# A change to a kernel

A Trainium2 kernel in Tile for eight cores. Each change is traced through the code before it is run; then its result is given, and at the end why.

## The inputs

From the reference program:

~~~python
kernel_name = 'mk_xattn_ffn_d1_seqx_r4_1ec210'
~~~

The reference program's inputs, by name, type and shape, before any split over the cores:

~~~text
x: bfloat16 [4, 512, 512]
ctx_512: bfloat16 [4, 1601, 128]
L0_xattn_Wq: bfloat16 [2048, 512]
L0_xattn_w_kc_q: bfloat16 [16, 128, 384]
L0_xattn_w_kc_kv: bfloat16 [16, 128, 128]
L0_xattn_W_qr: bfloat16 [16, 384, 64]
L0_xattn_W_kr: bfloat16 [16, 128, 64]
L0_xattn_Wo: bfloat16 [512, 2048]
L0_ffn_router_w: bfloat16 [512, 8]
L0_ffn_router_b: bfloat16 [8]
L0_ffn_expert_w: bfloat16 [8, 512, 512]
L0_ffn_expert_b: bfloat16 [8, 512]
L0_ffn_proj_w: bfloat16 [512, 512]
L0_ffn_proj_b: bfloat16 [512]
L0_ffn_norm_w: bfloat16 [512]
~~~

## The kernel

This version passes the check below. Parts that the changes do not touch are left out, as marked.

~~~python
from contextlib import ExitStack
import ml_dtypes
import numpy as np
import concourse.bass as bass
from concourse import mybir
from concourse.replica_groups import get_cc_xor_peer_info
BF = mybir.dt.bfloat16
F32 = mybir.dt.float32
U32 = mybir.dt.uint32
I32 = mybir.dt.int32
ACT = mybir.ActivationFunctionType
ALU = mybir.AluOpType
PSUM = bass.MemoryType.PSUM
H, KD, DC, CQ, R = 16, 128, 128, 384, 64
D, L, E = 512, 1601, 8
NT = 13
Z_MIN, Z_MAX = 1e-25, 1e30
LAST = L - 12 * 128
def input_shard_spec():
    return {}
def _tables():
    bf = ml_dtypes.bfloat16
    inv = (1.0 / 10000.0 ** (np.arange(0, CQ, 2, dtype=np.float32) / CQ)).astype(np.float32)
# ... lines 24 to 26 left out
    half = CQ // 2
    sgn = np.concatenate([sin[:, half:], -sin[:, :half]], axis=1)
    qt = np.stack([cos.T.reshape(128, 3, 512), sgn.T.reshape(128, 3, 512)], axis=2)
    inv = (1.0 / 10000.0 ** (np.arange(0, DC, 2, dtype=np.float32) / DC)).astype(np.float32)
    f = np.arange(NT * 128, dtype=np.float32)[:, None] * inv[None, :]
    sin = np.repeat(np.sin(f), 2, axis=-1)
    cos = np.repeat(np.cos(f), 2, axis=-1)
    ss = np.concatenate([-sin[:, : DC // 2], sin[:, DC // 2 :]], axis=1)
    head = np.stack([cos[:1536].reshape(128, 12, DC), ss[:1536].reshape(128, 12, DC)], axis=1)
# ... lines 36 to 41 left out
def _exact_path(tc, ins, outs, d):
# ... lines 43 to 46 left out
    with ExitStack() as st:
        c1 = st.enter_context(tc.tile_pool(name="xc", bufs=1))
        w = st.enter_context(tc.tile_pool(name="xw", bufs=1))
        ps = st.enter_context(tc.tile_pool(name="xps", bufs=2, space=PSUM))
        psc = st.enter_context(tc.tile_pool(name="xpsc", bufs=1, space=PSUM))
        def load(name, shape, src, dt=BF):
            t = c1.tile(shape, dt, name="x_" + name)
            nc.sync.dma_start(t[:], src)
            return t
        idb = load("idb", [128, 128], d["idb"][:, :])
        idf = load("idf", [128, 128], d["idf"][:, :], F32)
        iota = load("iota", [128, E], d["iota"][:, :], F32)
        ktab = load("ktab", [128, 2, NT, DC], d["ktab"][:, :, :, :])
# ... lines 60 to 62 left out
        rbb = load("rbb", [128, E], ins["L0_ffn_router_b"][:].unsqueeze(0).broadcast_to([128, E]))
        prb = load("prb", [128, D], ins["L0_ffn_proj_b"][:].unsqueeze(0).broadcast_to([128, D]))
        nwb = load("nwb", [128, D], ins["L0_ffn_norm_w"][:].unsqueeze(0).broadcast_to([128, D]))
# ... lines 66 to 75 left out
        def rstd(var, eps):
            ve = w.tile([128, 1], F32, name="x_ve")
            nc.vector.tensor_scalar(ve[:], var, eps, None, ALU.add)
            rs = w.tile([128, 1], F32, name="x_rs")
            nc.gpsimd.tensor_tensor(rs[:], ve[:], neghalf[:], ALU.pow)
            return rs
        def layernorm(src, dt, name):
            s6 = w.tile([128, 6], F32, name="x_s6")
            nc.vector.bn_stats(s6[:], src)
            mv = w.tile([128, 2], F32, name="x_mv")
            nc.vector.bn_aggr(mv[:], s6[:])
            rs = rstd(mv[:, 1:2], 1e-5)
            o = w.tile([128, D], dt, name=name)
            nc.vector.tensor_scalar(o[:], src, mv[:, 0:1], rs[:], ALU.subtract, ALU.mult)
# ... lines 90 to 101 left out
        with tc.For_i(0, 16, 1) as T:
            b = T // 4
            xt = w.tile([128, D], BF, name="x_xt")
            nc.sync.dma_start(xt[:], x_d[bass.ds(T * 128, 128), :])
            raw = w.tile([128, NT, DC], BF, name="x_raw")
            nc.sync.dma_start(
                raw[:, 0:12, :], ins["ctx_512"][bass.ds(b, 1), 0:1536, :].rearrange("b (p t) d -> p (b t) d", p=128)
            )
            nc.sync.dma_start(
                raw[0:LAST, 12, :], ins["ctx_512"][bass.ds(b, 1), 1536:L, :].rearrange("b l d -> (b l) d")
            )
            qt = w.tile([128, 3, 2, 128], BF, name="x_qt")
            nc.sync.dma_start(qt[:], d["qtab"][:, :, :, bass.ds((T % 4) * 128, 128)])
            xn = layernorm(xt[:], BF, "x_xn")
            xnT = transposed([xn[:, c * 128 : c * 128 + 128] for c in range(4)], idb, BF, "x_xnT")
            ra = w.tile([128, NT, DC], BF, name="x_ra")
            rb = w.tile([128, NT, DC], BF, name="x_rb")
            kv = w.tile([128, NT, DC], BF, name="x_kv")
            kvT = w.tile([128, NT * 128], BF, name="x_kvT")
            for p, t0, t1 in ((128, 0, 12), (LAST, 12, 13)):
                s = (slice(0, p), slice(t0, t1))
                nc.vector.tensor_tensor(ra[s], raw[s], ktab[0:p, 0, t0:t1, :], ALU.mult)
                nc.vector.tensor_tensor(
                    rb[0:p, t0:t1, 0:64], raw[0:p, t0:t1, 64:128], ktab[0:p, 1, t0:t1, 0:64], ALU.mult
                )
                nc.vector.tensor_tensor(
                    rb[0:p, t0:t1, 64:128], raw[0:p, t0:t1, 0:64], ktab[0:p, 1, t0:t1, 64:128], ALU.mult
                )
                nc.vector.tensor_tensor(kv[s], ra[s], rb[s], ALU.add)
            for t in range(NT):
                p = 128 if t < 12 else LAST
                pk = ps.tile([128, 128], BF, name="x_pk", tag="xp")
                nc.tensor.transpose(pk[:, 0:p], kv[0:p, t, :], idb[0:p, 0:p])
                nc.vector.tensor_copy(kvT[:, t * 128 : t * 128 + p], pk[:, 0:p])
            acc = w.tile([128, D], F32, name="x_acc")
            nc.gpsimd.tensor_copy(acc[:], xt[:])
            with tc.For_i(0, H, 1) as h:
                wq = w.tile([128, D], BF, name="x_wq")
                nc.sync.dma_start(wq[:], ins["L0_xattn_Wq"][bass.ds(h * 128, 128), :])
                wkq = w.tile([128, CQ], BF, name="x_wkq")
                nc.sync.dma_start(wkq[:], ins["L0_xattn_w_kc_q"][bass.ds(h, 1), :, :].rearrange("h k q -> (h k) q"))
                wr = w.tile([128, 2, 3 * R], BF, name="x_wr")
                wrv = ins["L0_xattn_W_qr"][bass.ds(h, 1), :, :].rearrange("h (p c) r -> p (h c r)", c=3)
# ... lines 145 to 147 left out
                wk = w.tile([128, R], BF, name="x_wk")
                nc.sync.dma_start(wk[:], ins["L0_xattn_W_kr"][bass.ds(h, 1), :, :].rearrange("h d r -> (h d) r"))
                wv = w.tile([128, DC], BF, name="x_wv")
                nc.sync.dma_start(wv[:], ins["L0_xattn_w_kc_kv"][bass.ds(h, 1), :, :].rearrange("h k d -> (h k) d"))
                wo = w.tile([128, 4, KD], BF, name="x_wo")
                nc.sync.dma_start(
                    wo[:], ins["L0_xattn_Wo"][:, bass.ds(h * 128, 128)].rearrange("(c p) k -> p c k", p=128)
                )
                wqT = transposed([wq[:, c * 128 : c * 128 + 128] for c in range(4)], idb, BF, "x_wqT")
                wkT = transposed([wk[:]], idb, BF, "x_wkT")
                wvT = transposed([wv[:]], idb, BF, "x_wvT")
                woT = transposed([wo[:, c, :] for c in range(4)], idb, BF, "x_woT")
                pq = ps.tile([128, 128], F32, name="x_pq", tag="xp")
                for c in range(4):
                    cs = slice(c * 128, c * 128 + 128)
                    nc.tensor.matmul(pq[:], wqT[:, cs], xnT[:, cs], start=c == 0, stop=c == 3)
                qT = w.tile([128, 128], BF, name="x_qT")
                nc.vector.tensor_copy(qT[:], pq[:])
                rp = w.tile([128, 3, 2, 128], BF, name="x_rp")
                for c in range(3):
                    pb = ps.tile([128, 128], F32, name="x_pb", tag="xp")
                    nc.tensor.matmul(pb[:], wkq[:, c::3], qT[:], start=True, stop=True)
                    qb = w.tile([128, 128], BF, name="x_qb")
                    nc.vector.tensor_copy(qb[:], pb[:])
                    nc.vector.tensor_tensor(
                        rp[:, c], qb[:].unsqueeze(1).broadcast_to([128, 2, 128]), qt[:, c], ALU.mult
                    )
                pr = ps.tile([128, 128], F32, name="x_pr", tag="xp")
                for n in range(6):
                    c, v = n // 2, n % 2
                    nc.tensor.matmul(pr[0:64], wr[:, v, c * R : c * R + R], rp[:, c, v], start=n == 0, stop=n == 5)
                qr = w.tile([128, 128], BF, name="x_qr")
                nc.vector.tensor_copy(qr[0:64], pr[0:64])
                pa = ps.tile([128, 128], F32, name="x_pa", tag="xp")
                nc.tensor.matmul(pa[:], wkT[0:64, 0:128], qr[0:64], start=True, stop=True)
                qa = w.tile([128, 128], BF, name="x_qa")
                nc.vector.tensor_copy(qa[:], pa[:])
                S = psc.tile([128, 2048], F32, name="x_S")
                for o in range(0, L, 512):
                    m = min(512, L - o)
                    nc.tensor.matmul(S[:, o : o + m], qa[:], kvT[:, o : o + m], start=True, stop=True)
# ... lines 189 to 196 left out
                nc.vector.tensor_scalar(Pn[:], P[:], rz[:], None, ALU.mult)
                PT = w.tile([128, NT, 128], BF, name="x_PT")
                for t in range(NT):
                    p = 128 if t < 12 else LAST
                    pp = ps.tile([128, 128], BF, name="x_pp", tag="xp")
                    nc.tensor.transpose(pp[0:p], Pn[:, t * 128 : t * 128 + p], idb[:])
                    nc.vector.tensor_copy(PT[0:p, t, :], pp[0:p])
                pc = ps.tile([128, 128], F32, name="x_pc", tag="xp")
                for t in range(NT):
                    p = 128 if t < 12 else LAST
                    nc.tensor.matmul(pc[:], kv[0:p, t, :], PT[0:p, t, :], start=t == 0, stop=t == NT - 1)
# ... lines 208 to 215 left out
                nc.vector.tensor_tensor(acc[:], acc[:], po[:], ALU.add)
# ... lines 217 to 224 left out
            nc.vector.tensor_tensor(lg[:], plg[:], rbb[:], ALU.add)
# ... lines 226 to 235 left out
            ds = w.tile([128, 1], F32, name="x_ds")
            nc.vector.tensor_scalar(ds[:], ed[:], 1.0, None, ALU.add)
            w1 = w.tile([128, 1], F32, name="x_w1")
            nc.vector.reciprocal(w1[:], ds[:])
            w2 = w.tile([128, 1], F32, name="x_w2")
            nc.vector.tensor_tensor(w2[:], ed[:], w1[:], ALU.mult)
            fw = w.tile([128, E], F32, name="x_fw")
            fw2 = w.tile([128, E], F32, name="x_fw2")
            nc.vector.tensor_scalar(fw[:], iota[:], i8f[:, 0:1], w1[:], ALU.is_equal, ALU.mult)
            nc.vector.tensor_scalar(fw2[:], iota[:], i8f[:, 1:2], w2[:], ALU.is_equal, ALU.mult)
            nc.vector.tensor_tensor(fw[:], fw[:], fw2[:], ALU.add)
            cb = w.tile([128, D], F32, name="x_cb")
            nc.gpsimd.memset(cb[:], 0.0)
            for e in range(E):
# ... lines 250 to 255 left out
                nc.vector.scalar_tensor_tensor(cb[:], sl[:], fw[:, e : e + 1], cb[:], ALU.mult, ALU.add)
            cbb = w.tile([128, D], BF, name="x_cbb")
            nc.vector.tensor_copy(cbb[:], cb[:])
            cbT = transposed([cbb[:, c * 128 : c * 128 + 128] for c in range(4)], idb, BF, "x_cbT")
# ... lines 260 to 263 left out
            nc.vector.tensor_tensor(y[:], py[:], xn2[:], ALU.add)
            nc.vector.tensor_tensor(y[:], y[:], prb[:], ALU.add)
# ... lines 266 to 269 left out
            nc.vector.tensor_scalar(ms[:], ss[:], 1.0 / D, None, ALU.mult)
            rr = rstd(ms[:], 1e-6)
            nc.vector.tensor_tensor(y[:], y[:], nwb[:], ALU.mult)
            o = w.tile([128, D], BF, name="x_o")
            nc.vector.scalar_tensor_tensor(o[:], y[:], rr[:], acc[:], ALU.mult, ALU.add)
            nc.sync.dma_start(out_d[bass.ds(T * 128, 128), :], o[:])
def kernel(tc, ins, outs):
    nc = tc.nc
    qt_np, kt_np, sel_np = _tables()
    qtab_d = nc.inline_tensor(qt_np, name="qtab")
    ktab_d = nc.inline_tensor(kt_np, name="ktab")
    sel_d = nc.inline_tensor(sel_np, name="bsel")
    idb_d = nc.inline_tensor(np.eye(128).astype(ml_dtypes.bfloat16), name="idb")
    idf_d = nc.inline_tensor(np.eye(128).astype(np.float32), name="idf")
    iota_d = nc.inline_tensor(np.tile(np.arange(E, dtype=np.float32), (128, 1)), name="iota")
    x_d = ins["x"][:, :, :].flatten_outer_dims()
    ctx_d = ins["ctx_512"]
    wq_d = ins["L0_xattn_Wq"]
    wkcq_d = ins["L0_xattn_w_kc_q"]
    wkckv_d = ins["L0_xattn_w_kc_kv"]
    wqr_v = ins["L0_xattn_W_qr"][:, :, :].rearrange("h (p c) r -> p h (c r)", c=3)
    wkr_d = ins["L0_xattn_W_kr"]
    wo_d = ins["L0_xattn_Wo"]
    ovw = outs[0][:, :, :].flatten_outer_dims().rearrange("(r t p) f -> t p r f", t=2, p=128)
    pid = nc.sync.partition_id()
    batch = pid // 2
    top = ExitStack()
    with top:
        const = top.enter_context(tc.tile_pool(name="const", bufs=1))
        work = top.enter_context(tc.tile_pool(name="work", bufs=2))
        pbuf = top.enter_context(tc.tile_pool(name="pbuf", bufs=2))
        ff = top.enter_context(tc.tile_pool(name="ff", bufs=1))
        at = top.enter_context(tc.tile_pool(name="at", bufs=2))
        stS = ExitStack()
        psS = stS.enter_context(tc.tile_pool(name="psS", bufs=2, space=PSUM, side="right"))
        psO = top.enter_context(tc.tile_pool(name="psO", bufs=2, space=PSUM))
        phP = ExitStack()
        psP = phP.enter_context(tc.tile_pool(name="psP", bufs=2, space=PSUM))
        pp = phP.enter_context(tc.tile_pool(name="pp", bufs=1))
        pw = phP.enter_context(tc.tile_pool(name="pw", bufs=2))
        x_t = const.tile([128, 2, D], BF, name="x_t")
        nc.sync.dma_start(x_t[:], x_d[bass.ds(pid * 256, 256), :].rearrange("(t p) n -> p t n", p=128))
        idb = const.tile([128, 128], BF, name="idb_t")
        nc.sync.dma_start(idb[:], idb_d[:, :])
        wkr = pp.tile([128, H, R], BF, name="wkr")
# ... lines 315 to 351 stand in the diff
        load_r(3)
        woT = const.tile([128, H, D], BF, name="woT")
        for g in range(4):
            nc.sync.dma_start_transpose(woT[:, 4 * g : 4 * g + 4, :], wo_d[:, g * 512 : g * 512 + 512])
        ew = ff.tile([128, E, 4, D], BF, name="ew")
        for e in range(E):
            nc.sync.dma_start(ew[:, e], ins["L0_ffn_expert_w"][e, :, :].rearrange("(c p) f -> p c f", p=128))
        pwt = ff.tile([128, 4, D], BF, name="pwt")
        nc.sync.dma_start(pwt[:], ins["L0_ffn_proj_w"][:, :].rearrange("(c p) f -> p c f", p=128))
        sel = ff.tile([128, E, 128], BF, name="sel")
        nc.sync.dma_start(sel[:], sel_d[:, :, :])
        eb = ff.tile([128, D], BF, name="eb")
        nc.gpsimd.memset(eb[:], 0.0)
        nc.sync.dma_start(eb[0:E], ins["L0_ffn_expert_b"][:, :])
        rwb = ff.tile([128, 4, E], BF, name="rwb")
        nc.sync.dma_start(rwb[:], ins["L0_ffn_router_w"][:, :].rearrange("(c p) e -> p c e", p=128))
        rbb = ff.tile([128, E], BF, name="rbb")
        nc.sync.dma_start(rbb[:], ins["L0_ffn_router_b"][:].unsqueeze(0).broadcast_to([128, E]))
        prb = ff.tile([128, D], BF, name="prb")
        nc.sync.dma_start(prb[:], ins["L0_ffn_proj_b"][:].unsqueeze(0).broadcast_to([128, D]))
        nwb = ff.tile([128, D], BF, name="nwb")
        nc.sync.dma_start(nwb[:], ins["L0_ffn_norm_w"][:].unsqueeze(0).broadcast_to([128, D]))
        iota = ff.tile([128, E], F32, name="iota_t")
        nc.sync.dma_start(iota[:], iota_d[:, :])
        neghalf = const.tile([128, 2], F32, name="neghalf")
        nc.gpsimd.memset(neghalf[:], -0.5)
        ones = const.tile([128, 128], BF, name="ones")
        nc.gpsimd.memset(ones[:], 1.0)
        econst = const.tile([128, 1], F32, name="econst")
        nc.gpsimd.memset(econst[:], float(np.e))
        warm = const.tile([128, 1], F32, name="warm")
        nc.scalar.activation(warm[:], neghalf[:, 0:1], ACT.Exp)
        def rstd_of(var_ap, eps, n, tag):
            ve = work.tile([128, n], F32, name=tag + "_ve")
            nc.vector.tensor_scalar(ve[:], var_ap, eps, None, ALU.add)
            rs = work.tile([128, n], F32, name=tag + "_rs")
            nc.gpsimd.tensor_tensor(rs[:], ve[:], neghalf[:, 0:n], ALU.pow)
            return rs
        xn = pp.tile([128, 2, D], BF, name="xn")
        mv = work.tile([128, 2, 2], F32, name="mv1")
        for t in range(2):
            st = work.tile([128, 6], F32, name="st1")
            nc.vector.bn_stats(st[:], x_t[:, t, :])
            nc.vector.bn_aggr(mv[:, t, :], st[:])
        xnT = pp.tile([128, 4, 256], BF, name="xnT")
        for t in range(2):
            rs1 = rstd_of(mv[:, t, 1:2], 1e-5, 1, f"ln1{t}")
            nc.vector.tensor_scalar(xn[:, t, :], x_t[:, t, :], mv[:, t, 0:1], rs1[:], ALU.subtract, ALU.mult)
            pxt = psO.tile([128, 4, 128], BF, name="pxt", tag="O")
            for cc in range(4):
                nc.tensor.transpose(pxt[:, cc, :], xn[:, t, cc * 128 : cc * 128 + 128], idb[:])
            dst = xnT[:, :, t * 128 : t * 128 + 128]
            if t == 0:
                nc.scalar.copy(dst, pxt[:])
            else:
                nc.vector.tensor_copy(dst, pxt[:])
        kv = const.tile([128, NT, 130], BF, name="kv")
# ... lines 409 to 451 stand in the diff
                        nc.tensor.matmul(
                            pq[:, i, :],
                            wqT[g][:, cc, (i0 + i) * 128 : (i0 + i) * 128 + 128],
                            xnT[:, cc, :],
                            start=cc == 0,
                            stop=cc == 3,
                        )
                if g == 0 or i0 == 0:
                    nc.scalar.copy(qTs[g][:, i0 : i0 + 2], pq[:])
# ... lines 461 to 472 stand in the diff
                        nc.tensor.matmul(
                            pb[:, i, :], wkcq[g][:, i0 + i, c::3], qTs[g][:, i0 + i, :], start=True, stop=True
                        )
                    qb = pw.tile([128, 2, 256], BF, name="qb", bufs=3)
                    if g == 1 and c == 1:
# ... lines 478 to 516 stand in the diff
            pa = [pbank(2) for _ in range(2)]
            for j in range(2):
                for s in range(2):
                    nc.tensor.matmul(
                        pa[s][:, j, :],
                        wkrT[64 * s : 64 * s + 64, 2 * g + j, :],
                        qr[64 * s : 64 * s + 64, j, :],
                        start=True,
                        stop=True,
                    )
            for s in range(2):
                dst = qa[g][:, :, s : s + 3 : 2, :].rearrange("p t h q -> p h t q")
                src = pa[s][:].rearrange("p h (t q) -> p h t q", t=2)
                if s == 0:
                    nc.scalar.copy(dst, src)
                else:
# ... lines 533 to 544 stand in the diff
                if gi < 6:
                    for k in range(2):
                        lt = 2 * gi + k
                        nc.tensor.matmul(S[:, k, :], kvT[:, lt * 128 : lt * 128 + 128], mov, start=True, stop=True)
                    nc.scalar.activation(P[:, 2 * gi : 2 * gi + 2, :], S[:], ACT.Exp)
                else:
                    nc.tensor.matmul(S[0:LAST, 0, :], kvT[:, 1536:L], mov, start=True, stop=True)
# ... lines 552 to 558 stand in the diff
                O = psO.tile([128, 2, 129], F32, name="O", tag="O")
                for s in range(2):
                    i = 2 * jj + s
                    for lt in range(NT):
                        p = 128 if lt < 12 else LAST
                        nc.tensor.matmul(
                            O[:, s, :],
                            P[0:p, lt, i * 128 : i * 128 + 128],
                            kv[0:p, lt, 0:129],
                            start=lt == 0,
                            stop=lt == NT - 1,
                        )
                        n += 1
                        if n % 9 == 0:
                            yield
                rz = rzall[:, 4 * u + 2 * jj : 4 * u + 2 * jj + 2]
                nc.vector.reciprocal(rz, O[:, :, 128])
                nc.vector.tensor_tensor(
                    ctxn[:, 2 * jj : 2 * jj + 2, :],
                    O[:, :, 0:128],
                    rz.unsqueeze(2).broadcast_to([128, 2, 128]),
                    ALU.mult,
                )
            yield
            pt = psO.tile([128, 512], BF, name="pt", tag="O")
            for i in range(4):
                nc.tensor.transpose(pt[:, i * 128 : i * 128 + 128], ctxn[:, i, :], idb[:])
            cT = at.tile([128, 4, 128], BF, name="cT")
            nc.vector.tensor_copy(cT[:].rearrange("p a b -> p (a b)"), pt[:])
# ... lines 588 to 594 stand in the diff
            lTs[u] = lT
# ... lines 596 to 608 stand in the diff
        everys = []
        def ffn_pre(t):
            x1 = aw.tile([128, D], F32, name="x1")
            nc.vector.tensor_tensor(x1[:], ao[t][:], x_t[:, t, :], ALU.add)
            st = work.tile([128, 6], F32, name="st2")
            nc.vector.bn_stats(st[:], x1[:])
            mv2 = work.tile([128, 2], F32, name="mv2")
            nc.vector.bn_aggr(mv2[:], st[:])
            rs = rstd_of(mv2[:, 1:2], 1e-5, 1, "ln2")
            xh = aw.tile([128, D], BF, name="xh")
            nc.vector.tensor_scalar(xh[:], x1[:], mv2[:, 0:1], rs[:], ALU.subtract, ALU.mult)
            px = psA.tile([128, 2, 4, 128], BF, name="px", tag=f"A{t}")
            for c in range(4):
                nc.tensor.transpose(px[:, 0, c, :], xh[:, c * 128 : c * 128 + 128], idb[:])
            xn2 = aw.tile([128, D], F32, name="xn2")
            nc.vector.tensor_scalar(xn2[:], x1[:], mv2[:, 0:1], rs[:], ALU.subtract, ALU.mult)
            xl = aw.tile([128, D], BF, name="xl")
            nc.vector.tensor_tensor(xl[:], xn2[:], xh[:], ALU.subtract)
            for c in range(4):
                nc.tensor.transpose(px[:, 1, c, :], xl[:, c * 128 : c * 128 + 128], idb[:])
            xT = aw.tile([128, 2, 4, 128], BF, name="xT")
            nc.vector.tensor_copy(xT[:], px[:])
            xn2b = aw.tile([128, D], F32, name="xn2b")
            nc.gpsimd.tensor_tensor(xn2b[:], xn2[:], prb[:], ALU.add)
            plg = psA.tile([128, E], F32, name="plg", tag=f"A{t}")
            for n in range(8):
                nc.tensor.matmul(plg[:], xT[:, n // 4, n % 4, :], rwb[:, n % 4, :], start=n == 0, stop=n == 7)
            lg = work.tile([128, E], F32, name="lg")
            nc.vector.tensor_tensor(lg[:], plg[:], rbb[:], ALU.add)
            m8 = work.tile([128, 8], F32, name="m8")
            nc.vector.max(m8[:], lg[:])
            i8 = work.tile([128, 8], U32, name="i8")
            nc.vector.max_index(i8[:], m8[:], lg[:])
            dd = work.tile([128, 1], F32, name="dd")
            nc.vector.tensor_tensor(dd[:], m8[:, 1:2], m8[:, 0:1], ALU.subtract)
            ed = work.tile([128, 1], F32, name="ed")
            nc.gpsimd.tensor_tensor(ed[:], econst[:], dd[:], ALU.pow)
# ... lines 646 to 648 left out
            ds = work.tile([128, 1], F32, name="ds")
            nc.vector.tensor_scalar(ds[:], ed[:], 1.0, None, ALU.add)
            nc.vector.reciprocal(w[:, 0:1], ds[:])
            nc.vector.tensor_tensor(w[:, 1:2], ed[:], w[:, 0:1], ALU.mult)
# ... lines 653 to 655 left out
            nc.vector.tensor_scalar(fw1[:], iota[:], i8f[:, 0:1], w[:, 0:1], ALU.is_equal, ALU.mult)
            nc.vector.tensor_scalar(fw2[:], iota[:], i8f[:, 1:2], w[:, 1:2], ALU.is_equal, ALU.mult)
            nc.vector.tensor_tensor(fw, fw1[:], fw2[:], ALU.add)
            pw_ = psA.tile([128, 128], BF, name="pw_", tag=f"A{t}")
            nc.tensor.transpose(pw_[:], fwp[t][:], idb[:])
# ... lines 661 to 669 left out
        def ffn_main(t, cc):
# ... lines 671 to 674 left out
            for e0 in range(0, E, 2):
                for k in range(2):
                    e = e0 + k
                    ph = psF[0].tile([128, 4, 128], F32, name="ph", tag="F")
                    for f in range(4):
                        fs = slice(f * 128, f * 128 + 128)
# ... lines 681 to 690 left out
                    sl = aw.tile([128, 4, 128], BF, name="sl", bufs=6)
# ... lines 692 to 696 left out
                    sw = aw.tile([128, 4, 128], BF, name="sw", bufs=3)
                    nc.vector.tensor_tensor(
                        sw[:], sl[:], fwB[:, e, :].unsqueeze(1).broadcast_to([128, 4, 128]), ALU.mult
# ... lines 700 to 702 left out
                    else:
                        nacc = aw.tile([128, 4, 128], BF, name="acc", bufs=3)
                        nc.vector.tensor_tensor(nacc[:], sw[:], acc[:], ALU.add)
# ... lines 706 to 709 left out
            halves = [slice(0, D // 2), slice(D // 2, D)]
# ... lines 711 to 714 left out
            for k, hs in enumerate(halves):
                if k == 0:
                    po = psA.tile([128, D // 2], F32, name="po", tag=f"A{t}")
                else:
                    po = psO.tile([128, D // 2], F32, name="po", tag="O")
                for c in range(4):
                    nc.tensor.matmul(po[:], acc[:, c, :], pwt[:, c, hs], start=c == 0, stop=c == 3)
                nc.vector.tensor_tensor(y[:, hs], po[:], xn2b[:, hs], ALU.add)
                nc.scalar.activation(sq[:, hs], y[:, hs], ACT.Square, accum_out=ss[k][:])
                if k == 0:
                    se = work.tile([128, 1], F32, name="se")
                    nc.vector.tensor_scalar(se[:], ss[0][:], 1e-6 * D, None, ALU.add)
            rr = work.tile([128, 1], F32, name="rr")
            if last:
                sa = work.tile([128, 1], F32, name="sa")
                last_act.append(nc.scalar.activation(sa[:], ss[1][:], ACT.Sqrt, bias=se[:]))
                nc.vector.reciprocal(rr[:], sa[:])
            else:
                sa = work.tile([128, 1], F32, name="sa")
                nc.gpsimd.tensor_tensor(sa[:], ss[1][:], se[:], ALU.add)
                nc.gpsimd.tensor_tensor(rr[:], sa[:], neghalf[:, 0:1], ALU.pow)
            for hs in halves:
                nc.vector.tensor_tensor(yw[:, hs], y[:, hs], nws[:, hs], ALU.mult)
            if last:
                pieces = [(hs, 0, everys[1 + k], cc.sems[1 + k]) for k, hs in enumerate(halves)]
            else:
                pieces = [(slice(0, D), 32, everys[0], cc.sems[0])]
            mines = []
            for n, (hs, extra, ev, sem) in enumerate(pieces):
                w = hs.stop - hs.start
                mine = aw.tile([128, w + extra], BF, name=f"mine{t}{n}", bufs=1)
                mines.append(mine)
                if extra:
                    okl = work.tile([128, 32], F32, name="okl")
                    nc.vector.tensor_scalar(okl[:], rzall[:], 1.0 / Z_MAX, None, ALU.is_ge)
                    nc.vector.scalar_tensor_tensor(mine[:, w:], rzall[:], 1.0 / Z_MIN, okl[:], ALU.is_le, ALU.mult)
                nc.vector.scalar_tensor_tensor(mine[:, 0:w], yw[:, hs], rr[:], x1[:, hs], ALU.mult, ALU.add)
            for arm in tc.SwitchCoreId([mybir.EngineType.Pool], n=128):
                r = arm.logical % 8
                if r == 0:
                    incs = sum(
                        get_cc_xor_peer_info(arm.logical + k, k, node_id_4=arm.node_id_4).peer_dma_mask.bit_count()
                        for k in range(1, 8)
                    )
                    cc.wait_entry_barrier(synchronizes=[ev[:] for _, _, ev, _ in pieces])
                    for mine, (_, _, ev, sem) in zip(mines, pieces):
                        nc.gpsimd.tensor_copy(ev[:, 0, :], mine[:])
                        cc.wait_inc(sem, incs, acquire=[ev[:]])
                else:
                    peer = get_cc_xor_peer_info(arm.logical, r, node_id_4=arm.node_id_4)
                    for mine, (_, _, ev, sem) in zip(mines, pieces):
                        cc.remote_dma(
                            ev[:, r, :],
                            mine[:],
                            remote_sem=sem,
                            pid=peer.peer_pid,
                            routing_id=peer.peer_routing_id,
                            dma_engine_mask=peer.peer_dma_mask,
                        )
            for hs, _, ev, _ in pieces:
                nc.sync.dma_start(ovw[t][:, :, hs], ev[:, :, 0 : hs.stop - hs.start])
        def drain(*gens):
# ... lines 777 to 790 stand in the diff
                    yield from stage1(g + 1)
                yield from stage3(g)
                if g < 3:
                    yield from stage2(g + 1)
        def attention():
            tails = iter(())
            for u in range(8):
                for P in scores(u):
                    next(tails, None)
                    yield u
                drain(tails)
                tails = pv(u, P)
            stS.close()
            psF.append(top.enter_context(tc.tile_pool(name="psF", bufs=4, space=PSUM, side="right", reuse_waits="tile")))
            drain(tails)
            yield 8
        qs = qpieces()
        pending = []
        wo_next = 0
# ... lines 810 to 816 stand in the diff
                    next(qs)
                except StopIteration:
                    open_p = False
                    phP.close()
                    psA = top.enter_context(tc.tile_pool(name="psA", bufs=1, space=PSUM, reuse_waits="tile"))
                    ao = [psA.tile([128, 512], F32, name="ao0", tag="A0"), None]
                    aw = top.enter_context(tc.tile_pool(name="aw", bufs=2, reuse_waits="tile"))
                    nws = aw.tile([128, D], F32, name="nws", bufs=1)
                    nc.gpsimd.tensor_scalar(nws[:], nwb[:], float(D) ** 0.5, None, ALU.mult)
                    for n, w in enumerate((D + 32, D // 2, D // 2)):
                        ev = aw.tile([128, 8, w], BF, name=f"every{n}", bufs=1)
                        nc.gpsimd.memset(ev[:], 1.0)
                        everys.append(ev)
                    fwp = [aw.tile([128, 128], BF, name=f"fwp{t}", bufs=1) for t in range(2)]
                    for t in range(2):
                        nc.gpsimd.memset(fwp[t][:], 0.0)
                    peb = psA.tile([128, 4, 128], BF, name="peb", tag="A1")
                    for c in range(4):
                        nc.tensor.transpose(peb[:, c, :], eb[:, c * 128 : c * 128 + 128], idb[:])
                    ebT = aw.tile([128, 4, E], F32, name="ebT", bufs=1)
                    nc.vector.tensor_copy(ebT[:], peb[:, :, 0:E])
                    ao[1] = psA.tile([128, 512], F32, name="ao1", tag="A1")
            if open_p:
                pass
            elif wo_next in lTs:
                wo(wo_next)
                wo_next += 1
        while wo_next < 8:
            wo(wo_next)
            wo_next += 1
        groups = [list(range(8))]
        with tc.collective(replica_groups=groups, shared_outs=[ev[:] for ev in everys], sems=3) as cc:
            ffn_main(0, cc)
            ffn_main(1, cc)
        pf = psO.tile([128, 8, 32], F32, name="pf", tag="O")
        nc.tensor.matmul(pf[:], ones[:], everys[0][:, :, D : D + 32], start=True, stop=True)
        nok = work.tile([128, 1], F32, name="nok")
# ... lines 854 to 864 left out
    with tc.If(unsafe > 0):
        _exact_path(tc, ins, outs, dict(qtab=qtab_d, ktab=ktab_d, sel=sel_d, idb=idb_d, idf=idf_d, iota=iota_d))
~~~

## The check

Each version is built for the chip and then run in the instruction-level simulator with its race detector on. The run must end, and the outputs must be finite and agree with the reference within bounds. A version can fail by a data race, a semaphore race, a deadlock, NaN or inf, wrong values, a read of memory that it has not written, or a refusal by the build. The simulator fills memory that was never written with NaN and refuses most reads of bytes that still belong to an earlier tile. Tile gives a tile its slot at its first write; tiles of one tag take their slots in the order in which the code first writes them, while other ready work may be reordered; a deadlock over slots is found when the kernel is built.

## Change 1, to the kernel above

~~~diff
--- before.py
+++ after.py
@@ -315,37 +315,48 @@
         qtab = pp.tile([128, 3, 2, 256], BF, name="qtab_t")
         kv_raw = pp.tile([128, NT, DC], BF, name="kv_raw")
         ktab = pp.tile([128, 2, NT, DC], BF, name="ktab_t")
-        wqT, wkcq, wqr, wqrR = {}, {}, {}, {}
+        wqT, wkcq, wqr = {}, {}, {}
         def load_q(g):
             load_wq(g)
             load_wk(g)
-        def load_wq(g):
-            wqT[g] = pp.tile([128, 4, 512], BF, name="wqT", bufs=3)
-            nc.sync.dma_start_transpose(wqT[g][:], wq_d[g * 512 : (g + 1) * 512, :])
-        def load_wk(g):
-            wkcq[g] = pp.tile([128, 4, CQ], BF, name="wkcq", bufs=3)
-            nc.sync.dma_start(wkcq[g][:], wkcq_d[g * 4 : g * 4 + 4, :, :].rearrange("h k q -> k h q"))
-        def load_r(g):
-            wqr[g] = pp.tile([128, 4, 3 * R], BF, name="wqr", bufs=3)
-            nc.sync.dma_start(wqr[g][:], wqr_v[:, 4 * g : 4 * g + 4, :])
-        def rot(g):
-            wqrR[g] = pp.tile([128, 4, 3 * R], BF, name="wqrR", bufs=1)
-            src = wqr_v[:, 4 * g : 4 * g + 4, :]
-            nc.sync.dma_start(wqrR[g][0:64], src[64:128])
-            nc.sync.dma_start(wqrR[g][64:128], src[0:64])
-        load_q(0)
-        nc.sync.dma_start(qtab[:], qtab_d[:, :, :, bass.ds((pid % 2) * 256, 256)])
-        load_r(0)
-        rot(0)
+        def load_wq(g, a=0, b=4):
+            if a == 0:
+                wqT[g] = pp.tile([128, 4, 512], BF, name="wqT", bufs=3)
+            nc.sync.dma_start_transpose(
+                wqT[g][:, :, a * 128 : b * 128], wq_d[g * 512 + a * 128 : g * 512 + b * 128, :]
+            )
+        def load_wk(g, a=0, b=4):
+            if a == 0:
+                wkcq[g] = pp.tile([128, 4, CQ], BF, name="wkcq", bufs=3)
+            nc.sync.dma_start(wkcq[g][:, a:b], wkcq_d[g * 4 + a : g * 4 + b, :, :].rearrange("h k q -> k h q"))
+        def load_r(g, a=0, b=4):
+            if a == 0:
+                wqr[g] = pp.tile([128, 4, 3 * R], BF, name="wqr", bufs=3)
+            nc.sync.dma_start(wqr[g][:, a:b], wqr_v[:, 4 * g + a : 4 * g + b, :])
+        def load_wkr(a, b):
+            nc.sync.dma_start(wkr[:, a:b], wkr_d[a:b, :, :].rearrange("h d r -> d h r"))
+        load_wq(0, 0, 2)
+        load_wk(0, 0, 2)
         nc.sync.dma_start(
             kv_raw[:, 0:12, :], ctx_d[bass.ds(batch, 1), 0:1536, :].rearrange("b (p t) d -> p (b t) d", p=128)
         )
+        nc.sync.dma_start(ktab[:, :, 0:8], ktab_d[:, :, 0:8, :])
+        nc.sync.dma_start(qtab[:], qtab_d[:, :, :, bass.ds((pid % 2) * 256, 256)])
+        load_r(0, 0, 2)
+        wqrR = pp.tile([128, 2, 3 * R], BF, name="wqrR")
+        nc.sync.dma_start(wqrR[0:64], wqr_v[64:128, 0:2, :])
+        nc.sync.dma_start(wqrR[64:128], wqr_v[0:64, 0:2, :])
+        load_wkr(0, 4)
+        nc.sync.dma_start(ktab[:, :, 8:13], ktab_d[:, :, 8:13, :])
         nc.sync.dma_start(kv_raw[0:LAST, 12, :], ctx_d[bass.ds(batch, 1), 1536:L, :].rearrange("b l d -> (b l) d"))
-        nc.sync.dma_start(ktab[:], ktab_d[:, :, :, :])
-        nc.sync.dma_start(wkr[:], wkr_d[:, :, :].rearrange("h d r -> d h r"))
-        for g in range(1, 3):
-            load_q(g)
-            load_r(g)
+        load_wq(0, 2, 4)
+        load_wk(0, 2, 4)
+        load_r(0, 2, 4)
+        load_q(1)
+        load_wkr(4, 16)
+        load_r(1)
+        load_q(2)
+        load_r(2)
         wkvT = const.tile([128, H * KD], BF, name="wkvT")
         nc.sync.dma_start_transpose(wkvT[:], wkckv_d[:, :, :].flatten_outer_dims())
         load_q(3)
@@ -409,43 +420,43 @@
         nc.gpsimd.memset(kv[:, :, 128:130], 1.0)
         kvT = const.tile([128, NT * 128], BF, name="kvT")
         wkrT = pp.tile([128, 8, 128], BF, name="wkrT")
-        def kv_rope():
-            ra = pp.tile([128, NT, DC], BF, name="ra")
-            rb = pp.tile([128, NT, DC], BF, name="rb")
-            for p, t0, t1 in ((128, 0, 8), (128, 8, 12), (LAST, 12, 13)):
-                s = (slice(0, p), slice(t0, t1))
-                eng = nc.vector if t1 < 12 else nc.gpsimd
-                eng.tensor_tensor(ra[s], kv_raw[s], ktab[0:p, 0, t0:t1, :], ALU.mult)
-                eng.tensor_tensor(
-                    rb[0:p, t0:t1, 0:64], kv_raw[0:p, t0:t1, 64:128], ktab[0:p, 1, t0:t1, 0:64], ALU.mult
-                )
-                eng.tensor_tensor(
-                    rb[0:p, t0:t1, 64:128], kv_raw[0:p, t0:t1, 0:64], ktab[0:p, 1, t0:t1, 64:128], ALU.mult
-                )
-                eng.tensor_tensor(kv[0:p, t0:t1, 0:128], ra[s], rb[s], ALU.add)
-        def kv_tr():
-            for t0, t1 in ((0, 8), (8, 13)):
-                pk = psO.tile([128, 1024], BF, name="pk", tag="O")
-                n = 0
-                for t in range(t0, t1):
-                    p = 128 if t < 12 else LAST
-                    nc.tensor.transpose(pk[:, n : n + p], kv[0:p, t, 0:128], idb[0:p, 0:p])
-                    n += p
-                nc.scalar.copy(kvT[:, t0 * 128 : t0 * 128 + n], pk[:, 0:n])
-        def wkr_prep():
+        ra = pp.tile([128, NT, DC], BF, name="ra")
+        rb = pp.tile([128, NT, DC], BF, name="rb")
+        def kv_rope(eng, p, t0, t1):
+            s = (slice(0, p), slice(t0, t1))
+            eng.tensor_tensor(ra[s], kv_raw[s], ktab[0:p, 0, t0:t1, :], ALU.mult)
+            eng.tensor_tensor(
+                rb[0:p, t0:t1, 0:64], kv_raw[0:p, t0:t1, 64:128], ktab[0:p, 1, t0:t1, 0:64], ALU.mult
+            )
+            eng.tensor_tensor(
+                rb[0:p, t0:t1, 64:128], kv_raw[0:p, t0:t1, 0:64], ktab[0:p, 1, t0:t1, 64:128], ALU.mult
+            )
+            eng.tensor_tensor(kv[0:p, t0:t1, 0:128], ra[s], rb[s], ALU.add)
+        def kv_tr(t0, t1):
             pk = psO.tile([128, 1024], BF, name="pk", tag="O")
-            for j in range(8):
+            n = 0
+            for t in range(t0, t1):
+                p = 128 if t < 12 else LAST
+                nc.tensor.transpose(pk[:, n : n + p], kv[0:p, t, 0:128], idb[0:p, 0:p])
+                n += p
+            nc.scalar.copy(kvT[:, t0 * 128 : t0 * 128 + n], pk[:, 0:n])
+        def wkr_prep(j0, j1):
+            pk = psO.tile([128, 1024], BF, name="pk", tag="O")
+            for j in range(j0, j1):
                 nc.tensor.transpose(
                     pk[:, j * 128 : j * 128 + 128], wkr[:, 2 * j : 2 * j + 2, :].rearrange("p a b -> p (a b)"), idb[:]
                 )
-            nc.scalar.copy(wkrT[:].rearrange("p a b -> p (a b)"), pk[:])
-        qa = [const.tile([128, 2, 4, 128], BF, name=f"qa{g}") for g in range(4)]
+            nc.scalar.copy(
+                wkrT[:, j0:j1].rearrange("p a b -> p (a b)"), pk[:, j0 * 128 : j1 * 128]
+            )
+        qa = [const.tile([128, 2, 2, 2, 128] if g == 0 else [128, 2, 4, 128], BF, name=f"qa{g}") for g in range(4)]
         qTs, rps, qbs = {}, {}, {}
         def pbank(n):
             return psP.tile([128, n, 256], F32, name="pq", tag="P")
-        def stage1(g):
-            qTs[g] = pw.tile([128, 4, 256], BF, name="qT")
-            for i0 in range(0, 4, 2):
+        def stage1(g, heads=(0, 2)):
+            if heads[0] == 0:
+                qTs[g] = pw.tile([128, 4, 256], BF, name="qT")
+            for i0 in heads:
                 pq = pbank(2)
                 for i in range(2):
                     for cc in range(4):
@@ -461,12 +472,14 @@
                 else:
                     nc.vector.tensor_copy(qTs[g][:, i0 : i0 + 2], pq[:])
                 yield
-        def stage2(g):
-            if g == 0:
-                rps[g] = [pw.tile([128, 2, 4, 256], BF, name="rp0", bufs=3) for _ in range(3)]
+        def stage2(g, heads=(0, 2)):
+            first = g == 0 and heads[0] == 0
+            if first:
+                rp0 = [pw.tile([128, 2, 2, 256], BF, name="rp0", bufs=3) for _ in range(3)]
+                rps["first"] = rp0
             else:
-                rps[g] = [pw.tile([128, 1, 4, 256], BF, name="rp", bufs=4) for _ in range(3)]
-            for i0 in range(0, 4, 2):
+                rps[g] = [pw.tile([128, 4, 256], BF, name="rp", bufs=6) for _ in range(3)]
+            for i0 in heads:
                 for c in range(3):
                     pb = pbank(2)
                     for i in range(2):
@@ -478,39 +491,62 @@
                         nc.vector.tensor_copy(qb[:], pb[:])
                     else:
                         nc.scalar.copy(qb[:], pb[:])
-                    if g > 0:
+                    if not first:
                         rc = pw.tile([128, 2, 256], BF, name="rc", bufs=2)
                         rs = pw.tile([128, 2, 256], BF, name="rs", bufs=2)
                         tab = qtab[:, c].unsqueeze(2).broadcast_to([128, 2, 2, 256])
                         nc.vector.tensor_tensor(rc[:], qb[:], tab[:, 0], ALU.mult)
                         nc.vector.tensor_tensor(rs[64:128], qb[0:64], tab[0:64, 1], ALU.mult)
                         nc.vector.tensor_tensor(rs[0:64], qb[64:128], tab[64:128, 1], ALU.mult)
-                        nc.gpsimd.tensor_tensor(rps[g][c][:, 0, i0 : i0 + 2], rc[:], rs[:], ALU.add)
+                        nc.gpsimd.tensor_tensor(rps[g][c][:, i0 : i0 + 2], rc[:], rs[:], ALU.add)
                         yield
                         continue
                     nc.vector.tensor_tensor(
-                        rps[g][c][:, :, i0 : i0 + 2],
+                        rp0[c][:],
                         qb[:].unsqueeze(1).broadcast_to([128, 2, 2, 256]),
                         qtab[:, c].unsqueeze(2).broadcast_to([128, 2, 2, 256]),
                         ALU.mult,
                     )
                     yield
+        def q_r(pr, g, j):
+            first = g == 0 and j == 0
+            n = 0
+            for c in range(3):
+                for w in range(2 if first else 1):
+                    for s in range(2):
+                        i = 2 * j + s
+                        wt = wqrR if w else wqr[g]
+                        nc.tensor.matmul(
+                            pr[64 * s : 64 * s + 64],
+                            wt[:, i, c * R : c * R + R],
+                            rps["first"][c][:, w, i, :] if first else rps[g][c][:, i, :],
+                            start=n == 0,
+                            stop=n == (5 if first else 2),
+                            tile_position=(0, 64 * s),
+                        )
+                    n += 1
+        def stage3_pair(j):
+            pr = pbank(1)
+            q_r(pr[:, 0, :], 0, j)
+            qr = pw.tile([128, 256], BF, name="qr0", bufs=1)
+            nc.vector.tensor_copy(qr[:], pr[:, 0, :])
+            yield
+            pa = pbank(2)
+            for s in range(2):
+                nc.tensor.matmul(
+                    pa[:, s, :],
+                    wkrT[64 * s : 64 * s + 64, j, :],
+                    qr[64 * s : 64 * s + 64, :],
+                    start=True,
+                    stop=True,
+                )
+            for s, eng in enumerate((nc.scalar.copy, nc.vector.tensor_copy)):
+                eng(qa[0][:, j, :, s, :], pa[:, s, :].rearrange("p (t q) -> p t q", t=2))
+            yield
         def stage3(g):
             pr = pbank(2)
             for j in range(2):
-                n = 0
-                for c in range(3):
-                    for w, wt in enumerate((wqr, wqrR) if g == 0 else (wqr,)):
-                        for s in range(2):
-                            nc.tensor.matmul(
-                                pr[64 * s : 64 * s + 64, j, :],
-                                wt[g][:, 2 * j + s, c * R : c * R + R],
-                                rps[g][c][:, w, 2 * j + s, :],
-                                start=n == 0,
-                                stop=n == (5 if g == 0 else 2),
-                                tile_position=(0, 64 * s),
-                            )
-                        n += 1
+                q_r(pr[:, j, :], g, j)
             qr = pw.tile([128, 2, 256], BF, name="qr")
             nc.vector.tensor_copy(qr[:], pr[:])
             yield
@@ -533,12 +569,16 @@
                     nc.vector.tensor_copy(dst, src)
             yield
         ao = [None, None]
-        UNITS = [(0, 0), (1, 0), (0, 1), (0, 2), (0, 3), (1, 1), (1, 2), (1, 3)]
+        UNITS = []
+        for j in range(2):
+            UNITS.append(([(t, 2 * j + s) for t in range(2) for s in range(2)], qa[0][:, j]))
+        for t in range(2):
+            for g in range(1, 4):
+                UNITS.append(([(t, 4 * g + i) for i in range(4)], qa[g][:, t].unsqueeze(1)))
         lTs = {}
         rzall = const.tile([128, 32], F32, name="rzall")
         def scores(u):
-            t, g = UNITS[u]
-            mov = qa[g][:, t].rearrange("p h q -> p (h q)")
+            mov = UNITS[u][1].rearrange("p a b q -> p (a b q)")
             P = pbuf.tile([128, NT, 512], BF, name="P")
             for gi in range(7):
                 S = psS.tile([128, 2, 512], F32, name="S", tag="S")
@@ -552,7 +592,7 @@
                     nc.scalar.activation(P[0:LAST, 12, :], S[0:LAST, 0, :], ACT.Exp)
                 yield P
         def pv(u, P):
-            t, g = UNITS[u]
+            blocks = UNITS[u][0]
             ctxn = at.tile([128, 4, 128], BF, name="ctxn")
             n = 0
             for jj in range(2):
@@ -588,7 +628,7 @@
             yield
             pl = psO.tile([128, 4, 128], F32, name="pl", tag="O")
             for i in range(4):
-                h = 4 * g + i
+                h = blocks[i][1]
                 nc.tensor.matmul(pl[:, i, :], wkvT[:, h * 128 : h * 128 + 128], cT[:, i, :], start=True, stop=True)
             lT = at.tile([128, 4, 128], BF, name="lT", bufs=8)
             nc.vector.tensor_copy(lT[:], pl[:])
@@ -596,13 +636,12 @@
             yield
         wo_done = [0, 0]
         def wo(u):
-            t, g = UNITS[u]
-            for i in range(4):
-                h = 4 * g + i
+            for i, (t, h) in enumerate(UNITS[u][0]):
                 nc.tensor.matmul(ao[t][:], lTs[u][:, i, :], woT[:, h, :], start=wo_done[t] == 0, stop=wo_done[t] == 15)
                 wo_done[t] += 1
-            if wo_done[t] == 16:
-                ffn_pre(t)
+            for t in sorted({t for t, _ in UNITS[u][0]}):
+                if wo_done[t] == 16:
+                    ffn_pre(t)
         st_ = {}
         psF = []
         last_act = []
@@ -777,14 +816,21 @@
             for gen in gens:
                 for _ in gen:
                     pass
-        drain(stage1(0))
-        drain(stage2(0))
-        kv_rope()
-        wkr_prep()
-        kv_tr()
-        drain(stage3(0))
+        drain(stage1(0, (0,)))
+        kv_rope(nc.vector, 128, 0, 8)
+        drain(stage2(0, (0,)))
+        kv_tr(0, 8)
+        wkr_prep(0, 2)
+        drain(stage3_pair(0))
+        kv_rope(nc.vector, 128, 8, 12)
+        kv_rope(nc.gpsimd, LAST, 12, 13)
+        kv_tr(8, 13)
         def qpieces():
+            yield from stage1(0, (2,))
+            yield from stage2(0, (2,))
             yield from stage1(1)
+            yield from stage3_pair(1)
+            wkr_prep(2, 8)
             yield from stage2(1)
             for g in range(1, 4):
                 if g < 3:
@@ -810,7 +856,7 @@
         open_p = True
         due = 0.0
         for u in attention():
-            due += 1.2
+            due += 1.3
             while open_p and due >= 1:
                 due -= 1
                 try:
~~~

### Trace

1. The diff, in order.
   - Loads: `load_wq/wk/r` take head ranges, `load_wkr(a, b)` splits `wkr`, and `ktab` arrives as tiles 0:8 and 8:13. `wqrR` shrinks to one tile for heads 0 and 1.
   - `kv_rope`, `kv_tr` and `wkr_prep` take ranges. `ra` and `rb` move out of the function.
   - `qa[0]` becomes `[128, 2, 2, 2, 128]`.
   - `stage1` and `stage2` take `heads`. Tag `rp0` halves, and tag `rp` goes to 6 buffers.
   - New `q_r` and `stage3_pair`, with tile `qr0`.
   - `UNITS` becomes block lists plus access patterns; `scores`, `pv` and `wo` follow it.
   - Prologue: only heads 0 and 1 of group 0 are done before attention. `qpieces` takes over the rest.
   - Pacing: `due += 1.2` becomes `due += 1.3`.

2. Split loads. `load_wq(0, 0, 2)` creates `wqT[0]` and writes columns 0:256 of each chunk; `load_wq(0, 2, 4)` writes 256:512 into the same tile. `stage1(0, (0,))` reads `(i0 + i) * 128` for i = 0, 1, that is 0:256. `stage1(0, (2,))` reads 256:512. Both loads stand before both reads in the code. The transposes are all on the sync queue, so they form a single stream; the Trainium skill's DMA page puts the corruption hazard between different streams. `wkcq` and `wqr` divide the same way. `wkr` heads 0:4 feed `wkr_prep(0, 2)`, which reads heads 0 to 3. Every byte has a writer.

3. Is `ktab` or `kv_raw` read before its piece arrives? `kv_rope(nc.vector, 128, 0, 8)` reads table tiles 0:8. The later two calls read 8:12 and 12:13, from the second piece and from `kv_raw[0:LAST, 12, :]`. All are loaded earlier in code. `kv_tr(0, 8)` fills one 2 KiB bank with 8 × 128 bf16. `kv_tr(8, 13)` uses 4 × 128 + 65 = 577 columns. The odd last run has nothing after it that is copied. Closed.

4. Group 0, second half. `stage2(0, (2,))` has `first` false, so it makes `rps[0]` of three `[128, 4, 256]` tiles and writes only `i0 : i0 + 2` = 2:4. Does anyone read 0:2? `q_r(…, 0, 1)` uses i = 2 + s, so 2 and 3, with `wqr[0]`; `stage3(0)` is no longer called. For j = 0, `rp0[c][:, w, i, :]` and `wqrR[:, i]` use i = 0, 1, within shape. The matmul counter runs n = 0..5 with stop at 5, or 0..2 with stop at 2. Indices hold.

5. Slots. Tag `rp`, 6 buffers: `stage2(0)` takes 3, `stage2(1)` takes 3, and `stage2(2)` follows `stage3_pair(1)`, which is the reader of the first three. Bytes: `rp0` goes 12 → 6 KiB, `rp` goes 8 → 12 KiB, `wqrR` falls by 768 and `qr0` adds 512, so the total shrinks. `load_q(3)` needs slot 0 of `wqT` and `wkcq`, released by `stage1(0, (2,))` and `stage2(0, (2,))`, whose inputs were loaded earlier. `wkr_prep(2, 8)` inside `qpieces` takes one of two `O` slots and frees it at its own copy. No slot cycle appears.

6. Column order. `stage3_pair` writes `qa[0][:, j, :, s, :]`, so `scores` sees columns (t, s, q), index 2t + s. The block list `(t, 2 * j + s) for t … for s` matches. Later units use `qa[g][:, t].unsqueeze(1)`, head order 0..3. Merging an axis of size 1 already occurs in `"b (p t) d -> p (b t) d"`. `wo` spreads units 0 and 1 over `ao[0]` and `ao[1]`, which are tags A0 and A1 and hence separate banks; start and stop count 0 and 15 per t. Consistent.

7. Is each `qa` slice written before its `scores` in code order? The pieces advance only through `next(qs)` in the paced loop, and Tile builds dependencies from that order. Numbering the `next(qs)` calls by yields:
   - call 1: `stage1(0, (2,))`
   - 2–4: `stage2(0, (2,))`
   - 5–6: `stage1(1)`
   - 7–8: `stage3_pair(1)`, with `qa[0][:, 1]` written in call 8
   - 9–14: `wkr_prep(2, 8)`, then `stage2(1)`
   - 15–16: `stage1(2)`
   - 17–18: `stage3(1)`, with `qa[1]` written in call 18
   - 19–24: `stage2(2)`
   - 25–26: `stage1(3)`
   - 27–28: `stage3(2)`: call 27 stops after the `qr` copy, and call 28 writes `qa[2]`
   - 29–34: `stage2(3)`
   - 35–36: `stage3(3)`, with `qa[3]` written in call 36.

8. Demand. `scores` yields seven times per unit, and its first matmul is traced before the first of those yields. Unit u therefore starts after 7u loop bodies, with floor(1.3 × 7u) calls made.
   - Unit 1: 9.1 → 9 calls; 8 needed. Met.
   - Unit 2 (t = 0, g = 1): 18.2 → 18 calls; 18 needed. Met exactly.
   - Unit 3 (t = 0, g = 2): 27.3 → 27 calls; 28 needed. Short by one.
   - Unit 4 (g = 3): 36.4 → 36 calls; 36 needed. Met.

9. Could unit 3 be saved by another advance? Between units the generator drains only `tails`, which is `pv`. `qs = qpieces()` is not primed, and the loop lines are all printed. Rounding cannot turn 27.3 into 28. The second `stage3` yield comes after the copies, so call 27 leaves `qa[2]` without any writer. Before the change, `qa[2]` needed 22 calls and 1.2 × 21 gave 25, so the old pace had slack; the six added yields took it.

10. Consequence. `S[:, 0, :]` and `S[:, 1, :]` of unit 3, gi = 0, use `mov` from `qa[2][:, 0]` when no instruction in the order has written that tile. No dependency can make the matmul wait for a write traced later; that write is instead ordered after the read. The bytes are unwritten, or they belong to no slot yet.

11. Weighing. Loads, slots, layouts and accumulation close. The pace fault is fixed by counts at trace time and holds on every schedule. It should show as a read of `qa[2]` before its first write, ahead of any NaN in an output. Whether the builder itself objects to reading a tile without a slot is not printed; that is the lesser alternative.

Verdict before the run: it reads memory that it has not written, or goes out of bounds (chance of passing: 4 in 100).

### Result

The version failed with a data race.

~~~text
concourse.bass_interp.WorkerRaceCondition: Worker process crashed during simulation: 1 (exit code 1), 2 (exit code 1), 3 (exit code 1), 4 (exit code 1), 5 (exit code 1), 6 (exit code 1), 7 (exit code 1), 8 (exit code 1)
Worker 1 raised bass_rust.PsumBankConflict: PSUM bank conflict (core 0): PE WRITE(pq_319) and the earlier PE WRITE(pq_319) both use PSUM bank 3, partitions 0-31, and nothing orders them: the earlier instruction is PE instruction #100 and engine PE is only synchronized with PE instructions through #98. PSUM collision: two Tensor Engine matmuls from different row tiles (stationary operands at SBUF partitions 0 and 64, tiling mode 64x128) write the same PSUM bank quadrant (partitions 0-127 and 0-127) without ordering. The PE array runs different row tiles of one tiling mode concurrently; on trn2  [cut]
Prior Instruction I-320 :  PE Matmult wait:S[DVE_88]>=21 out=[dt.float32@pq_319_set:[[512, 128], [1, 256]]] in=[dt.bfloat16@qr0_317_set:[[256, 64], [1, 256]], dt.bfloat16@wkrT_246_set:[[1024, 64], [1, 128]]] start_tensor_calc=True stop_tensor_calc=True tile_size=(64, 128) tile_position=(0, 0) ldweights=False  layer=timed_kernel
Current Instruction I-321 :  PE Matmult out=[dt.float32@pq_319_set+256:[[512, 128], [1, 256]]] in=[dt.bfloat16@qr0_317_set+16384:[[256, 64], [1, 256]], dt.bfloat16@wkrT_246_set+65536:[[1024, 64], [1, 128]]] start_tensor_calc=True stop_tensor_calc=True tile_size=(64, 128) tile_position=(64, 0) ldweights=False  update:S[PE_88]+=2 layer=timed_kernel
Prior Instruction Traceback:
File "kernel.py", line 824, in kernel
drain(stage3_pair(0))
File "kernel.py", line 817, in drain
for _ in gen:
File "kernel.py", line 536, in stage3_pair
nc.tensor.matmul(
~~~

## Trying a fix

The message names two writes of `pq_319`, I-320 at tile position (0, 0) and I-321 at (64, 0), in PSUM bank 3; its text is cut after "on trn2". Both come from `stage3_pair(0)`. `pa = pbank(2)` is 2 × 256 fp32, one 2 KiB bank, and s = 0 and s = 1 read stationary rows 0:64 and 64:128 while writing its two halves. Queue order does not separate row tiles. The new `pa = pbank(2)` set this off; `stage3` gives each s its own tile. The repair must supply one bank per s, which keeps the two row tiles concurrent. `q_r` is clean: its tiles differ by column. Step 8 also found unit 3 reading `qa[2]` after 27 calls of the 28 needed, so the pace must reach 28/21.

~~~diff
--- before.py
+++ after.py
@@ -532,8 +532,8 @@
             nc.vector.tensor_copy(qr[:], pr[:, 0, :])
             yield
-            pa = pbank(2)
+            pa = [pbank(1) for _ in range(2)]
             for s in range(2):
                 nc.tensor.matmul(
-                    pa[:, s, :],
+                    pa[s][:, 0, :],
                     wkrT[64 * s : 64 * s + 64, j, :],
                     qr[64 * s : 64 * s + 64, :],
@@ -542,5 +542,5 @@
                 )
             for s, eng in enumerate((nc.scalar.copy, nc.vector.tensor_copy)):
-                eng(qa[0][:, j, :, s, :], pa[:, s, :].rearrange("p (t q) -> p t q", t=2))
+                eng(qa[0][:, j, :, s, :], pa[s][:, 0, :].rearrange("p (t q) -> p t q", t=2))
             yield
         def stage3(g):
@@ -857,5 +857,5 @@
         due = 0.0
         for u in attention():
-            due += 1.3
+            due += 1.4
             while open_p and due >= 1:
                 due -= 1
~~~

Each row tile now writes its own bank. Tag `P` still has two slots: the second `pa` tile takes the slot of `pr`, whose only reader is the `qr0` copy that the matmuls need anyway. At 1.4 the calls before units 1 to 4 are 9, 19, 29 and all 36, against 8, 18, 28 and 36. The pools then change at body 27, inside unit 3, before `stS.close()`. The remaining risk is a later fault in the reordered units or left-out lines. Chance of passing: 85 in 100.

The patched version passed the check.

The run confirms the patch as a whole; the patched version was not run on a chip. One bank per row half cures the collision without adding order between the row tiles. The rule alone does not demand separate banks, as the try put it: a wait that orders the two writes would satisfy it too. It gives up one spare slot of tag `P`, since `pr` and two `pa` tiles share two slots. The move to 1.4 rests on the trace's count: no run had the bank repair at 1.3. One `next(qs)` before the loop would also supply call 28.

## Why change 1 failed

The deciding rule is the Trainium skill's, on its PSUM page: different row tiles may not write one PSUM bank and quadrant at the same time, and software has to keep them apart. Before the change, group 0 went through `stage3`, whose `pa = [pbank(2) for _ in range(2)]` gave each row half its own bank.

A chip would meet the fault too: that page reports error 1004 for such writes at four or more fp32 columns, and these write 256.

The trace in hindsight. The deciding place, `pa = pbank(2)` in `stage3_pair`, was never tested for its bank. Step 4 checked `q_r`. Step 6 checked the banks of `ao[0]` and `ao[1]` but, for `stage3_pair`, only the column order of `qa`. Step 11 then closed "accumulation" with this bank unexamined, although the line of `stage3` printed in the kernel, `pa = [pbank(2) for _ in range(2)]`, showed the protected form.

The pace finding of steps 7 to 10 recounts correctly, and at 1.4 the patched version makes floor(29.4) = 29 calls before unit 3. What the shortfall alone would report was not run, so the verdict's read of unwritten memory stayed inference. The collision stands in the prologue, before any unit of attention, and is met first.

To carry over. When a change adds or regroups matmuls whose operands start at different partitions with a contraction under 128 rows, add up each output tile's bytes and check that different row tiles of one tiling mode never write one PSUM bank and quadrant unordered.
